# Reworked start-up and first three token groups: tensor-engine warm-up, weight piece sizes, pass split, and on-chip transposes for early tiles

A Trainium2 kernel in raw Bass for eight cores, reviewed for correctness before it was run.

## The reference

~~~python
import numpy as np
import jax
import jax.numpy as jnp
def _softmax(x, axis=-1):
    return jax.nn.softmax(x, axis=axis)
def _gelu(x):
    return jax.nn.gelu(x, approximate=True)
def _silu(x):
    return jax.nn.silu(x)
def _sigmoid(x):
    return jax.nn.sigmoid(x)
def _layernorm(x, axis=-1, eps=1e-5):
    m = jnp.mean(x, axis=axis, keepdims=True)
    v = jnp.var(x, axis=axis, keepdims=True)
    return (x - m) / jnp.sqrt(v + eps)
def _scatter_add(tgt, idx, src, axis=0):
    return tgt.at[idx].add(src)
def _segment_sum(src, seg, n):
    return jax.ops.segment_sum(src, seg, n)
kernel_name = 'mk_prb_d1_jaxref_1024_3d6b6d'
def setup_inputs(seed: int = 0):
    np.random.seed(seed)
    _w = jnp.asarray
    def _L0_attn_setup():
        import jax, jax.numpy as jnp
        import numpy as np
        D_K = 128
        key = jax.random.key(seed)
        ks = jax.random.split(key, 5)
        B, T, D = (4, 2048, 1024)
        scale = 0.02
        return {'x': jax.random.normal(ks[0], (B, T, D), dtype=jnp.float32), 'Wq': jax.random.normal(ks[1], (D, D_K), dtype=jnp.float32) * scale, 'Wk': jax.random.normal(ks[2], (D, D_K), dtype=jnp.float32) * scale, 'Wv': jax.random.normal(ks[3], (D, D_K), dtype=jnp.float32) * scale, 'Wo': jax.random.normal(ks[4], (D_K, D), dtype=jnp.float32) * scale}
    _L0_attn_in = _L0_attn_setup()
    def _L0_ffn_setup():
        import jax, jax.numpy as jnp
        import numpy as np
        B, S, D_MODEL, D_FF = (4, 2048, 1024, 4096)
        def _quantum_transform(hidden, theta, w_real, w_imag):
            imag = w_imag * jnp.sin(theta + hidden * 0.1)
            quantum_phase = jnp.cos(theta) * w_real + jnp.sin(theta) * w_imag
            return hidden + quantum_phase * imag * 0.1
        key = jax.random.key(seed)
        ks = jax.random.split(key, 8)
        return {'x': jax.random.normal(ks[0], (B, S, D_MODEL), dtype=jnp.float32), 'W1': jax.random.normal(ks[1], (D_MODEL, D_FF), dtype=jnp.float32) * (1.0 / np.sqrt(D_MODEL)), 'b1': jnp.zeros((D_FF,), dtype=jnp.float32), 'quantum_phases': jax.random.normal(ks[2], (D_FF,), dtype=jnp.float32) * (2.0 * np.pi), 'quantum_weights_real': jax.random.normal(ks[3], (D_FF,), dtype=jnp.float32) * 0.1, 'quantum_weights_imag': jax.random.normal(ks[4], (D_FF,), dtype=jnp.float32) * 0.1, 'W2': jax.random.normal(ks[5], (D_FF, D_MODEL), dtype=jnp.float32) * (1.0 / np.sqrt(D_FF)), 'b2': jnp.zeros((D_MODEL,), dtype=jnp.float32)}
    _L0_ffn_in = _L0_ffn_setup()
    _d = {
        "L0_attn_x": _L0_attn_in["x"],
        "L0_attn_Wq": _L0_attn_in["Wq"],
        "L0_attn_Wk": _L0_attn_in["Wk"],
        "L0_attn_Wv": _L0_attn_in["Wv"],
        "L0_attn_Wo": _L0_attn_in["Wo"],
        "L0_ffn_W1": _L0_ffn_in["W1"],
        "L0_ffn_b1": _L0_ffn_in["b1"],
        "L0_ffn_quantum_phases": _L0_ffn_in["quantum_phases"],
        "L0_ffn_quantum_weights_real": _L0_ffn_in["quantum_weights_real"],
        "L0_ffn_quantum_weights_imag": _L0_ffn_in["quantum_weights_imag"],
        "L0_ffn_W2": _L0_ffn_in["W2"],
        "L0_ffn_b2": _L0_ffn_in["b2"],
    }
    _x0 = _d["L0_attn_x"]
    _d["L0_attn_x"] = jax.random.normal(jax.random.fold_in(jax.random.key(seed), 1), (16, 2048, 1024), dtype=_x0.dtype)
    del _x0
    return _d
def reference(L0_attn_x, L0_attn_Wq, L0_attn_Wk, L0_attn_Wv, L0_attn_Wo, L0_ffn_W1, L0_ffn_b1, L0_ffn_quantum_phases, L0_ffn_quantum_weights_real, L0_ffn_quantum_weights_imag, L0_ffn_W2, L0_ffn_b2):
    def _L0_attn_ref(x, Wq, Wk, Wv, Wo):
        import jax, jax.numpy as jnp
        import numpy as np
        D_K = 128
        Q = x @ Wq
        K = x @ Wk
        V = x @ Wv
        d_k = Q.shape[-1]
        logits = jnp.einsum('bqd,bkd->bqk', Q, K) * d_k ** (-0.5)
        T = logits.shape[-1]
        causal = jnp.triu(jnp.ones((T, T), dtype=bool), k=1)
        logits = jnp.where(causal, -jnp.inf, logits)
        attn = jax.nn.softmax(logits, axis=-1)
        out = jnp.einsum('bqk,bkd->bqd', attn, V)
        return out @ Wo
    def _L0_ffn_ref(x, W1, b1, quantum_phases, quantum_weights_real, quantum_weights_imag, W2, b2):
        import jax, jax.numpy as jnp
        import numpy as np
        B, S, D_MODEL, D_FF = (4, 2048, 1024, 4096)
        def _quantum_transform(hidden, theta, w_real, w_imag):
            imag = w_imag * jnp.sin(theta + hidden * 0.1)
            quantum_phase = jnp.cos(theta) * w_real + jnp.sin(theta) * w_imag
            return hidden + quantum_phase * imag * 0.1
        hidden = jnp.einsum('bsd,df->bsf', x, W1) + b1
        q = _quantum_transform(hidden, quantum_phases, quantum_weights_real, quantum_weights_imag)
        act = jax.nn.relu(q)
        return jnp.einsum('bsf,fd->bsd', act, W2) + b2
    x = L0_attn_x
    xn = _layernorm(x, axis=-1)
    x = x + _L0_attn_ref(xn, L0_attn_Wq, L0_attn_Wk, L0_attn_Wv, L0_attn_Wo) + _L0_ffn_ref(xn, L0_ffn_W1, L0_ffn_b1, L0_ffn_quantum_phases, L0_ffn_quantum_weights_real, L0_ffn_quantum_weights_imag, L0_ffn_W2, L0_ffn_b2)
    return x
~~~

## The kernel before

This version passed the check below.

~~~python
import math
import numpy as np
import ml_dtypes
from contextlib import ExitStack
import concourse.bass as bass
import concourse.mybir as mybir
from concourse.bass_utils import run_bass_kernel_spmd
F32 = mybir.dt.float32
BF16 = mybir.dt.bfloat16
AF = mybir.ActivationFunctionType
ALU = mybir.AluOpType
AX = mybir.AxisListType
NCORE = 8
T = 2048
D = 1024
DK = 128
DFF = 4096
NSEQ = 2
NTOK = NSEQ * T
NCD = D // 128
NCF = DFF // 128
GT = 256
NG = NTOK // GT
GPS = T // GT
QSCALE = float(DK) ** -0.5
LNEPS = 1e-5
LAG = 5
NRB = 12
PIECES = (2, 2, 2, 2, 4, 4, 4, 4, 4, 4)
NPIECE = len(PIECES)
FIRST = [sum(PIECES[:p]) for p in range(NPIECE)]
PIECE_OF = [p for p in range(NPIECE) for _ in range(PIECES[p])]
MAGIC = 1.5 * 2.0 ** 23
PI_HI = 3.140625
PI_LO = math.pi - PI_HI
class Queue:
    def __init__(self, sem):
        self.sem = sem
        self.count = 0
        self.items = []
        self.passed = {}
    def after(self, *tokens):
        for tok in tokens:
            if tok is None:
                continue
            sem, value = tok
            if self.passed.get(sem.name, 0) >= value:
                continue
            self.passed[sem.name] = value
            self.items.append(lambda e, sem=sem, value=value: e.wait_ge(sem, value))
    def do(self, fn):
        self.items.append(fn)
    def mark(self, fn):
        self.count += 1
        self.items.append(lambda e: fn(e).then_inc(self.sem, 1))
        return (self.sem, self.count)
    def run(self, engine):
        for fn in self.items:
            fn(engine)
class Landing:
    def __init__(self, sem):
        self.sem = sem
        self.n = 0
    def start(self, queue, fn):
        self.n += 16
        queue.do(lambda e: fn(e).then_inc(self.sem, 16))
        return (self.sem, self.n)
def build_nc():
    nc = bass.Bass("TRN2", target_bir_lowering=False)
    def dram(name, shape, dt=F32, kind="ExternalInput"):
        return nc.dram_tensor(name, shape, dt, kind=kind).ap()
    x_in = dram("x", [NTOK, D])
    w1 = dram("w1", [D * DFF])
    w2 = dram("w2", [DFF * D])
    wqkv = dram("wqkv", [128, 3 * NCD * DK])
    wo = dram("wo", [DK, D])
    fpar = dram("fpar", [128, 4 * NCF])
    b2rep = dram("b2rep", [128, D])
    maskd = dram("maskd", [128, 128], BF16)
    idn = dram("idn", [128, 128], BF16)
    fcst = dram("fcst", [128, 8])
    out = dram("out", [NTOK, D], kind="ExternalOutput")
    with ExitStack() as ctx:
        def sbuf(name, shape, dt=F32):
            return ctx.enter_context(nc.sbuf_tensor(name, shape, dt))
        def psum(name, shape, dt=F32):
            return ctx.enter_context(nc.psum_tensor(name, shape, dt))
        def sem(name):
            return ctx.enter_context(nc.semaphore(name))
        W1_sb = sbuf("W1_sb", [128, NCD * DFF], BF16)
        W2_sb = sbuf("W2_sb", [128, NCF * D], BF16)
        Wqkv_sb = sbuf("Wqkv_sb", [128, 3 * NCD * DK], BF16)
        Wq_sb, Wk_sb, Wv_sb = (Wqkv_sb[:, i * NCD * DK:(i + 1) * NCD * DK]
                               for i in range(3))
        Wo_sb = sbuf("Wo_sb", [128, D], BF16)
        fp_sb = sbuf("fp_sb", [128, 4 * NCF])
        Rp_sb = sbuf("Rp_sb", [128, NCF])
        ph_sb = sbuf("ph_sb", [128, NCF])
        idn_sb = sbuf("idn_sb", [128, 128], BF16)
        mask_sb = sbuf("mask_sb", [128, 128], BF16)
        fc_sb = sbuf("fc_sb", [128, 8])
        X = [sbuf(f"X{i}", [128, D]) for i in range(5)]
        xn_tm = sbuf("xn_tm", [128, D], BF16)
        xn = [sbuf(f"xn{i}", [128, NCD * GT], BF16) for i in range(3)]
        Q_fm = sbuf("Q_fm", [128, GT], BF16)
        K_fm = sbuf("K_fm", [128, T], BF16)
        V_tm = sbuf("V_tm", [128, T], BF16)
        lg = sbuf("lg", [128, T])
        pr = sbuf("pr", [128, T], BF16)
        pT = sbuf("pT", [128, T], BF16)
        diag = sbuf("diag", [128, 128], BF16)
        o_fm = [sbuf(f"o_fm{i}", [128, GT], BF16) for i in range(2)]
        rb = [sbuf(f"rb{i}", [128, GT], BF16) for i in range(NRB)]
        ss = [sbuf(f"ss{i}", [128, GT], BF16) for i in range(2)]
        u2 = [sbuf(f"u2{i}", [128, GT]) for i in range(2)]
        bn = [sbuf(f"bn{i}", [128, 12]) for i in range(2)]
        mv = [sbuf(f"mv{i}", [128, 2]) for i in range(2)]
        rs = [sbuf(f"rs{i}", [128, 2]) for i in range(2)]
        mx = sbuf("mx", [128, 8])
        sm = [sbuf(f"sm{i}", [128, 2]) for i in range(2)]
        psO = [psum(f"psO{i}", [128, 512]) for i in range(4)]
        psW = [psum(f"psW{i}", [128, 512]) for i in range(2)]
        psA = [psum(f"psA{i}", [128, 512]) for i in range(2)]
        pe = Queue(sem("s_pe"))
        dve = Queue(sem("s_dve"))
        act = Queue(sem("s_act"))
        pool = Queue(sem("s_pool"))
        sp = Queue(sem("s_sp"))
        land = lambda name: Landing(sem(name))
        l_const = land("l_const")
        l_idn = land("l_idn")
        l_mask = land("l_mask")
        l_b2 = [land(f"l_b2_{i}") for i in range(5)]
        l_fc = land("l_fc")
        l_w1 = [land(f"l_w1_{i}") for i in range(NPIECE)]
        l_w2 = [land(f"l_w2_{i}") for i in range(NPIECE)]
        l_wqkv = land("l_wqkv")
        l_xt = land("l_xt")
        l_pt = land("l_pt")
        l_wo = land("l_wo")
        l_x = [land(f"l_x{i}") for i in range(5)]
        l_o = [[land(f"l_o{i}{h}") for h in range(2)] for i in range(5)]
        t_x = {}
        def load_x(tile, buf, *free):
            sp.after(*free)
            t_x[tile] = l_x[buf].start(sp, lambda e: e.dma_start(
                X[buf][:], x_in[tile * 128:(tile + 1) * 128, :]))
        load_x(0, 0)
        load_x(1, 1)
        load_x(2, 2)
        load_x(3, 3)
        t_const = l_const.start(act, lambda e: e.dma_start(fp_sb[:], fpar))
        t_fc = l_fc.start(act, lambda e: e.dma_start(fc_sb[:], fcst))
        t_idn = l_idn.start(act, lambda e: e.dma_start(idn_sb[:], idn))
        t_w1, t_w2 = {}, {}
        def load_w1(p):
            cols = NCD * PIECES[p] * 128
            src = w1[FIRST[p] * 128 * D:FIRST[p] * 128 * D + 128 * cols].rearrange(
                "(p c) -> p c", p=128)
            dst = W1_sb[:, FIRST[p] * D:FIRST[p] * D + cols]
            t_w1[p] = l_w1[p].start(pool, lambda e: e.dma_start(dst, src))
        def load_w2(p):
            cols = PIECES[p] * D
            src = w2[FIRST[p] * 128 * D:FIRST[p] * 128 * D + 128 * cols].rearrange(
                "(p c) -> p c", p=128)
            dst = W2_sb[:, FIRST[p] * D:FIRST[p] * D + cols]
            t_w2[p] = l_w2[p].start(pool, lambda e: e.dma_start(dst, src))
        def w1_block(c, k):
            p = PIECE_OF[c]
            at = FIRST[p] * D + (k * PIECES[p] + c - FIRST[p]) * 128
            return W1_sb[:, at:at + 128]
        load_w1(0)
        load_w2(0)
        load_w1(1)
        load_w2(1)
        b1c = fp_sb[:, 0:NCF]
        thc = fp_sb[:, NCF:2 * NCF]
        wrc = fp_sb[:, 2 * NCF:3 * NCF]
        wic = fp_sb[:, 3 * NCF:4 * NCF]
        tmp = [lg[:, i * NCF:(i + 1) * NCF] for i in range(6)]
        act.do(lambda e: e.preload_act_table_set("trig_and_small"))
        dve.after(t_const)
        k0 = dve.mark(lambda e: e.tensor_scalar(
            tmp[0], thc, 1.0 / math.pi, MAGIC, ALU.mult, ALU.add))
        dve.after(k0)
        k1 = dve.mark(lambda e: e.tensor_scalar(
            tmp[0], tmp[0], MAGIC, None, ALU.subtract))
        dve.after(k1)
        k2 = dve.mark(lambda e: e.scalar_tensor_tensor(
            tmp[1], tmp[0], -PI_HI, thc, ALU.mult, ALU.add))
        dve.after(k2)
        k3 = dve.mark(lambda e: e.scalar_tensor_tensor(
            tmp[1], tmp[0], -PI_LO, tmp[1], ALU.mult, ALU.add))
        act.after(k3, t_fc)
        act.do(lambda e: e.activation(tmp[2], tmp[1], AF.Sin))
        t_sc = act.mark(lambda e: e.activation(
            tmp[3], tmp[1], AF.Sin, bias=fc_sb[:, 0:1]))
        def phases():
            dve.after(t_sc)
            k4 = dve.mark(lambda e: e.tensor_tensor(tmp[4], tmp[3], wrc, ALU.mult))
            k5 = dve.mark(lambda e: e.tensor_tensor(tmp[5], tmp[2], wic, ALU.mult))
            dve.after(k5)
            k6 = dve.mark(lambda e: e.tensor_tensor(tmp[4], tmp[4], tmp[5], ALU.add))
            dve.after(k6)
            t_rp = dve.mark(lambda e: e.scalar_tensor_tensor(
                Rp_sb[:], tmp[4], 0.1, wic, ALU.mult, ALU.mult))
            t_ph = dve.mark(lambda e: e.scalar_tensor_tensor(
                ph_sb[:], b1c, 0.1, tmp[1], ALU.mult, ALU.add))
            return t_rp, t_ph
        bank_no = [0]
        bank_free = [None, None]
        def take_bank():
            b = bank_no[0] % 2
            bank_no[0] += 1
            return b, bank_free[b]
        t_xn = {}
        xn_buf = [g % 3 for g in range(NG)]
        t_tm_free = {}
        f1_done = {}
        ln_ix = [0]
        def ln_stats(tile, buf):
            i = ln_ix[0] % 2
            ln_ix[0] += 1
            dve.after(t_x[tile])
            dve.do(lambda e: e.bn_stats(bn[i][:, 0:6], X[buf][:, 0:512]))
            t = dve.mark(lambda e: e.bn_stats(bn[i][:, 6:12], X[buf][:, 512:1024]))
            dve.after(t)
            t = dve.mark(lambda e: e.bn_aggr(mv[i][:], bn[i][:]))
            pool.after(t)
            t = pool.mark(lambda e: e.tensor_scalar(
                rs[i][:, 0:1], mv[i][:, 1:2], LNEPS, None, ALU.add))
            pool.after(t, t_fc)
            t = pool.mark(lambda e: e.tensor_tensor(
                rs[i][:, 1:2], rs[i][:, 0:1], fc_sb[:, 1:2], ALU.pow))
            return i, t
        def ln_norm(buf, st, tm, tm_key):
            i, t = st
            dve.after(t, t_tm_free.get(tm_key))
            return dve.mark(lambda e: e.tensor_scalar(
                tm, X[buf][:], mv[i][:, 0:1], rs[i][:, 1:2],
                ALU.subtract, ALU.mult))
        def ln_transpose(tile, tm, tm_key, t_norm):
            g, tt = divmod(tile, 2)
            b, free = take_bank()
            ps = psA[b][:].bitcast(BF16)
            pe.after(t_norm, t_idn, free)
            for k in range(NCD):
                fn = lambda e, k=k: e.transpose(
                    ps[:, k * 128:(k + 1) * 128], tm[:, k * 128:(k + 1) * 128],
                    idn_sb[:])
                if k < NCD - 1:
                    pe.do(fn)
            t = pe.mark(fn)
            t_tm_free[tm_key] = t
            dve.after(t)
            dst = xn[xn_buf[g]][:].rearrange("p (k n) -> p k n", k=NCD)[
                :, :, tt * 128:(tt + 1) * 128]
            t_xn[g, tt] = bank_free[b] = dve.mark(lambda e: e.tensor_copy(
                dst, ps.rearrange("p (k n) -> p k n", k=NCD)))
        def ln_move(tile, t_norm):
            g, tt = divmod(tile, 2)
            dst = xn[xn_buf[g]][:].rearrange("p (k n) -> p k n", k=NCD)[
                :, :, tt * 128:(tt + 1) * 128]
            sp.after(t_norm, f1_done[g - 3] if g >= 3 else None)
            t_xn[g, tt] = t_tm_free["tm"] = l_xt.start(
                sp, lambda e: e.dma_start_transpose(dst, xn_tm[:]))
        t_q, t_k, t_v = {}, {}, {}
        def qk(g):
            b, free = take_bank()
            xg = xn[xn_buf[g]]
            pe.after(t_xn[g, 0], t_xn[g, 1], t_wqkv, free)
            for col, w in ((0, Wq_sb), (GT, Wk_sb)):
                for k in range(NCD):
                    fn = lambda e, k=k, col=col, w=w: e.matmul(
                        psA[b][:, col:col + GT], w[:, k * DK:(k + 1) * DK],
                        xg[:, k * GT:(k + 1) * GT], start=(k == 0),
                        stop=(k == NCD - 1), skip_group_check=True)
                    if col == 0 or k < NCD - 1:
                        pe.do(fn)
            t = pe.mark(fn)
            pos = (g % GPS) * GT
            act.after(t)
            t_q[g] = act.mark(lambda e: e.activation(
                Q_fm[:], psA[b][:, 0:GT], AF.Copy, scale=QSCALE))
            t_k[g] = bank_free[b] = act.mark(lambda e: e.copy(
                K_fm[:, pos:pos + GT], psA[b][:, GT:2 * GT]))
        def vv(g):
            b, free = take_bank()
            xg = xn[xn_buf[g]]
            pe.after(t_wqkv, free)
            for tt in range(2):
                for k in range(NCD):
                    fn = lambda e, k=k, tt=tt: e.matmul(
                        psA[b][:, tt * 128:(tt + 1) * 128],
                        xg[:, k * GT + tt * 128:k * GT + (tt + 1) * 128],
                        Wv_sb[:, k * DK:(k + 1) * DK], start=(k == 0),
                        stop=(k == NCD - 1), skip_group_check=True)
                    if tt == 0 or k < NCD - 1:
                        pe.do(fn)
            t = pe.mark(fn)
            pos = (g % GPS) * GT
            act.after(t)
            t_v[g] = bank_free[b] = act.mark(lambda e: e.copy(
                V_tm[:, pos:pos + GT], psA[b][:, 0:GT]))
        state = {"exp": None, "pt": None, "pv": None}
        t_max, t_exp, t_diag, t_pt, t_o = {}, {}, {}, {}, {}
        wo_done = {}
        seg_w = lambda J, si: min((J % 16 + 1) * 128 - si * 512, 512)
        n_seg = lambda J: (J % 16) // 4 + 1
        def logits(J, si):
            g, half = divmod(J, 2)
            w = seg_w(J, si)
            last = si == n_seg(J) - 1
            b, free = take_bank()
            pe.after(t_q[g], t_k[g], t_mask, t_idn, free)
            fn = lambda e: e.matmul(
                psA[b][:, 0:w], Q_fm[:, half * 128:(half + 1) * 128],
                K_fm[:, si * 512:si * 512 + w], start=True, stop=not last,
                skip_group_check=True)
            if last:
                pe.do(fn)
                fn = lambda e: e.matmul(
                    psA[b][:, w - 128:w], idn_sb[:], mask_sb[:], start=False,
                    stop=True, skip_group_check=True)
            t = pe.mark(fn)
            dve.after(t, state["exp"])
            t = dve.mark(lambda e: e.tensor_scalar(
                lg[:, si * 512:si * 512 + w], psA[b][:, 0:w], 1.0, None,
                ALU.mult, ALU.max, accum_out=mx[:, si:si + 1]))
            bank_free[b] = t
            if last:
                dve.after(t)
                t_max[J] = dve.mark(lambda e: e.tensor_reduce(
                    mx[:, 4:5], mx[:, 0:si + 1], AX.X, ALU.max, negate=True))
        def expo(J):
            n = (J % 16 + 1) * 128
            act.do(lambda e: e.preload_act_table_set("exp_and_others"))
            act.after(t_max[J], state["pt"])
            state["exp"] = t_exp[J] = act.mark(lambda e: e.activation(
                pr[:, 0:n], lg[:, 0:n], AF.Exp, bias=mx[:, 4:5],
                accum_out=sm[J % 2][:, 0:1]))
            act.do(lambda e: e.preload_act_table_set("trig_and_small"))
            dve.after(t_exp[J])
            t = dve.mark(lambda e: e.reciprocal(sm[J % 2][:, 1:2], sm[J % 2][:, 0:1]))
            if J >= 4:
                dve.after(t)
                state["exp"] = t_diag[J] = dve.mark(lambda e: e.tensor_scalar(
                    pr[:, 0:n], pr[:, 0:n], sm[J % 2][:, 1:2], None, ALU.mult))
                return
            dve.after(t, state["pt"])
            t_diag[J] = dve.mark(lambda e: e.tensor_scalar(
                diag[:], idn_sb[:], sm[J % 2][:, 1:2], None, ALU.mult))
        def probs_move(J):
            n = (J % 16 + 1) * 128
            dst = pT[:, 0:n].rearrange("p (c q) -> p c q", q=128)
            sp.after(t_diag[J], state["pv"])
            state["pt"] = t_pt[J, n_seg(J) - 1] = l_pt.start(
                sp, lambda e: e.dma_start_transpose(dst, pr[:, 0:n]))
        def probs_t(J, si):
            w = seg_w(J, si)
            b, free = take_bank()
            pe.after(t_diag[J], free)
            for c in range(w // 128):
                fn = lambda e, c=c: e.matmul(
                    psA[b][:, c * 128:(c + 1) * 128],
                    pr[:, si * 512 + c * 128:si * 512 + (c + 1) * 128],
                    diag[:], start=True, stop=True, skip_group_check=True)
                if c < w // 128 - 1:
                    pe.do(fn)
            state["pt"] = t = pe.mark(fn)
            act.after(t)
            t_pt[J, si] = bank_free[b] = act.mark(lambda e: e.copy(
                pT[:, si * 512:si * 512 + w], psA[b][:, 0:w]))
        def weighted(J):
            g, half = divmod(J, 2)
            qi = J % 16
            b, free = take_bank()
            pe.after(t_pt[J, n_seg(J) - 1], t_v[g], free)
            for c in range(qi + 1):
                fn = lambda e, c=c: e.matmul(
                    psA[b][:, 0:128], V_tm[:, c * 128:(c + 1) * 128],
                    pT[:, c * 128:(c + 1) * 128], start=(c == 0),
                    stop=(c == qi), skip_group_check=True)
                if c < qi:
                    pe.do(fn)
            state["pv"] = t = pe.mark(fn)
            act.after(t, wo_done[g - 2] if g >= 2 else None)
            t_o[J] = bank_free[b] = act.mark(lambda e: e.copy(
                o_fm[g % 2][:, half * 128:(half + 1) * 128], psA[b][:, 0:128]))
        passes = [(0, 0, 6), (1, 0, 10), (0, 6, 18), (1, 10, 24), (0, 18, 32),
                  (1, 24, 32)]
        passes += [(g, 0, NCF) for g in range(2, NG)]
        units = [(g, c, c == a, c == b - 1, b == NCF)
                 for g, a, b in passes for c in range(a, b)]
        NU = len(units)
        t_sin, t_stt, t_relu, t_f2 = {}, {}, {}, {}
        bank_out = [None] * 4
        res = {}
        t_res = {}
        def f1(u):
            g, c = units[u][:2]
            xg = xn[xn_buf[g]]
            pe.after(t_w1[PIECE_OF[c]], t_xn[g, 0], t_xn[g, 1], t_stt.get(u - 2))
            for k in range(NCD):
                fn = lambda e, k=k: e.matmul(
                    psW[u % 2][:, 0:GT],
                    w1_block(c, k),
                    xg[:, k * GT:(k + 1) * GT], start=(k == 0),
                    stop=(k == NCD - 1), skip_group_check=True)
                if k < NCD - 1:
                    pe.do(fn)
            t = pe.mark(fn)
            f1_done[g] = t
            act.after(t, t_ph, t_stt.get(u - 2))
            t_sin[u] = act.mark(lambda e: e.activation(
                ss[u % 2][:], psW[u % 2][:, 0:GT], AF.Sin, scale=0.1,
                bias=ph_sb[:, c:c + 1]))
            if u >= 1:
                relu(u - 1)
            dve.after(t_sin[u], t_rp)
            t_stt[u] = dve.mark(lambda e: e.scalar_tensor_tensor(
                u2[u % 2][:], ss[u % 2][:], Rp_sb[:, c:c + 1],
                psW[u % 2][:, 0:GT], ALU.mult, ALU.add))
        def relu(u):
            c = units[u][1]
            dve.after(t_stt[u], t_f2.get(u - NRB))
            t_relu[u] = dve.mark(lambda e: e.tensor_scalar(
                rb[u % NRB][:], u2[u % 2][:], b1c[:, c:c + 1], 0.0,
                ALU.add, ALU.max))
        def evict(g, i, done, final):
            tt, h = divmod(i, 2)
            xt = X[res[g][tt]]
            dve.after(done, t_res[g][tt] if final else None)
            partial[g, i] = bank_out[i] = dve.mark(lambda e: e.tensor_tensor(
                xt[:, h * 512:(h + 1) * 512], psO[i][:],
                xt[:, h * 512:(h + 1) * 512], ALU.add))
            return bank_out[i]
        def store(g, i, t):
            tt, h = divmod(i, 2)
            buf = res[g][tt]
            tile = 2 * g + tt
            sp.after(t)
            return l_o[buf][h].start(sp, lambda e: e.dma_start(
                out[tile * 128:(tile + 1) * 128, h * 512:(h + 1) * 512],
                X[buf][:, h * 512:(h + 1) * 512]))
        x_free = []
        partial = {}
        def wo_share(g):
            pe.after(t_wo, t_o[2 * g], t_o[2 * g + 1])
            for i in range(4):
                tt, h = divmod(i, 2)
                fn = lambda e, i=i, tt=tt, h=h: e.matmul(
                    psO[i][:], o_fm[g % 2][:, tt * 128:(tt + 1) * 128],
                    Wo_sb[:, h * 512:(h + 1) * 512], start=False,
                    stop=False, skip_group_check=True)
                if i < 3:
                    pe.do(fn)
            wo_done[g] = pe.mark(fn)
        def f2(us):
            g = units[us[0]][0]
            first, last, final = units[us[0]][2], units[us[-1]][3], units[us[-1]][4]
            for u in us:
                pe.after(t_relu[u], t_w2[PIECE_OF[units[u][1]]])
            for i in range(4):
                tt, h = divmod(i, 2)
                if first:
                    pe.after(bank_out[i])
                for u in us:
                    c = units[u][1]
                    fn = lambda e, i=i, tt=tt, h=h, u=u, c=c: e.matmul(
                        psO[i][:], rb[u % NRB][:, tt * 128:(tt + 1) * 128],
                        W2_sb[:, c * D + h * 512:c * D + (h + 1) * 512],
                        start=first and u == us[0], stop=last and u == us[-1],
                        skip_group_check=True)
                    if u == us[-1] and (last or i == 3):
                        done = pe.mark(fn)
                    else:
                        pe.do(fn)
                if last:
                    t = evict(g, i, done, final)
                    if final:
                        t = store(g, i, t)
                        if h == 1:
                            buf = res[g][tt]
                            x_free.append((buf, (
                                (l_o[buf][0].sem, l_o[buf][0].n), t)))
            for u in us:
                t_f2[u] = done
        plan = {}
        def at(slot, fn):
            plan.setdefault(slot, []).append(fn)
        ln_state = {}
        def take_x(tile):
            buf, free = x_free.pop(0)
            load_x(tile, buf, *free)
            return buf
        def plan_ln(g):
            base = 32 * (g - 2)
            a, b = 2 * g, 2 * g + 1
            def load(tile):
                ln_state[tile] = 4 if tile == 4 else take_x(tile)
            def stats(tile):
                ln_state[tile] = (ln_state[tile], ln_stats(tile, ln_state[tile]))
            def norm(tile):
                buf, st = ln_state[tile]
                t = ln_norm(buf, st, xn_tm[:], "tm")
                ln_state[tile] = t
                x_free.append((buf, (t,)))
            def trans(tile):
                ln_move(tile, ln_state[tile])
            if a != 4:
                at(base + 6, lambda: load(a))
            else:
                ln_state[a] = 4
            at(base + 12, lambda: stats(a))
            at(base + 13, lambda: norm(a))
            at(base + 15, lambda: load(b))
            wait = 6 if g == 3 else 0
            at(base + 18 + wait, lambda: trans(a))
            at(base + 20, lambda: stats(b))
            at(base + 23 + wait // 2, lambda: norm(b))
            at(base + 26 + wait // 3, lambda: trans(b))
        lag = {}
        def plan_tile(J, l0, e0, t0, p0):
            for si in range(n_seg(J)):
                at(l0 + si, lambda si=si: logits(J, si))
                at(t0 + 2 * (si // 2), lambda si=si: probs_t(J, si))
            at(e0, lambda: expo(J))
            at(p0, lambda: weighted(J))
            lag[e0 + 2] = lag[e0 + 3] = 3
            lag[e0 + 4] = lag[e0 + 5] = 4
        def plan_att(g):
            base = 32 * (g - 1)
            a, b = 2 * g, 2 * g + 1
            at(base + 3, lambda: qk(g))
            at(base + 4, lambda: vv(g))
            for si in range(n_seg(a)):
                at(base + 5 + si, lambda si=si: logits(a, si))
                at(base + 18 + (0, 0, 1, 2)[si], lambda si=si: logits(b, si))
            at(base + 10, lambda: expo(a))
            at(base + 22, lambda: expo(b))
            at(base + 11, lambda: probs_move(a))
            at(base + 26, lambda: weighted(a))
            at(base + 26, lambda: probs_move(b))
            at(base + 33, lambda: weighted(b))
            for s, e, left in ((12, 14, 3), (14, 18, 4), (24, 26, 3), (26, 33, 4)):
                for slot in range(base + s, base + e):
                    lag[slot] = left
        def plan_res(g):
            base = 32 * g
            def load(tt):
                res.setdefault(g, []).append(take_x(2 * g + tt))
            for tt in range(2):
                at(base + 16 + 2 * tt, lambda tt=tt: load(tt))
                at(base + 19 + 2 * tt, lambda tt=tt: add_b2(g, tt, t_x[2 * g + tt]))
            at(base + 14, lambda: wo_share(g))
        def add_b2(g, tt, *ready):
            buf = res[g][tt]
            pool.after(*ready)
            t = l_b2[buf].start(pool, lambda e: e.dma_start(
                X[buf][:], b2rep, accum_op=ALU.add))
            t_res.setdefault(g, []).append(t)
        tms = [(xn_tm[:], "tm"), (pr[:, 0:D], "p0"), (pr[:, D:2 * D], "p1"),
               (lg[:, 1024:1536].bitcast(BF16), "lg")]
        sts, norms = {}, {}
        sts[0] = ln_stats(0, 0)
        t_rp, t_ph = phases()
        sts[1] = ln_stats(1, 1)
        load_w1(2)
        load_w2(2)
        def norm(tile):
            norms[tile] = ln_norm(tile, sts[tile], *tms[tile])
        norm(0)
        norm(1)
        ln_transpose(0, *tms[0], norms[0])
        ln_transpose(1, *tms[1], norms[1])
        sp.after(norms[1])
        load_x(4, 4)
        t_mask = l_mask.start(sp, lambda e: e.dma_start(mask_sb[:], maskd))
        for tile in (2, 3):
            sts[tile] = ln_stats(tile, tile)
        load_w1(3)
        load_w2(3)
        t_wqkv = l_wqkv.start(pool, lambda e: e.dma_start(Wqkv_sb[:], wqkv))
        load_w1(4)
        load_w2(4)
        t_wo = l_wo.start(pool, lambda e: e.dma_start(Wo_sb[:], wo))
        for p in range(5, NPIECE):
            load_w1(p)
            load_w2(p)
        at(0, lambda: norm(2))
        at(1, lambda: norm(3))
        at(2, lambda: ln_transpose(2, *tms[2], norms[2]))
        at(4, lambda: ln_transpose(3, *tms[3], norms[3]))
        def first_attention():
            state["exp"] = t_rp
            dve.after(t_tm_free["lg"], t_ph)
            state["pt"] = t_tm_free["p1"]
            act.after(t_tm_free["p0"])
        res[0], res[1] = [0, 1], [2, 3]
        for tt in range(2):
            at(40, lambda tt=tt: add_b2(0, tt, partial[0, 2 * tt], partial[0, 2 * tt + 1]))
            at(50, lambda tt=tt: add_b2(1, tt, partial[1, 2 * tt], partial[1, 2 * tt + 1]))
        at(30, lambda: wo_share(0))
        at(41, lambda: wo_share(1))
        at(18, lambda: qk(0))
        at(19, lambda: vv(0))
        at(20, first_attention)
        plan_tile(0, 20, 21, 23, 24)
        plan_tile(1, 22, 25, 27, 28)
        at(27, lambda: qk(1))
        at(28, lambda: vv(1))
        plan_tile(2, 29, 30, 32, 33)
        plan_tile(3, 31, 34, 36, 37)
        for g in range(2, NG):
            plan_ln(g)
            plan_att(g)
            plan_res(g)
        pass_end = [u for u in range(NU) if units[u][3]]
        end_of = [min(e for e in pass_end if e >= u) for u in range(NU)]
        nxt = 0
        for slot in range(NU + 4):
            if slot < NU:
                f1(slot)
            elif slot == NU:
                relu(NU - 1)
            for fn in plan.pop(slot, []):
                fn()
            while nxt < NU and slot - nxt >= lag.get(slot, LAG):
                end = end_of[nxt]
                if nxt < end - 2:
                    f2([nxt])
                    nxt += 1
                elif slot >= end + 3:
                    f2(list(range(nxt, end + 1)))
                    nxt = end + 1
                else:
                    break
        assert nxt == NU and not plan
        for buf in range(5):
            for h in range(2):
                if l_o[buf][h].n:
                    sp.after((l_o[buf][h].sem, l_o[buf][h].n))
        with nc.Block() as block:
            @block.sync
            def _(e):
                sp.run(e)
            @block.gpsimd
            def _(e):
                pool.run(e)
            @block.vector
            def _(e):
                dve.run(e)
            @block.scalar
            def _(e):
                act.run(e)
            @block.tensor
            def _(e):
                pe.run(e)
    return nc
def kernel(L0_attn_x, L0_attn_Wq, L0_attn_Wk, L0_attn_Wv, L0_attn_Wo,
           L0_ffn_W1, L0_ffn_b1, L0_ffn_quantum_phases,
           L0_ffn_quantum_weights_real, L0_ffn_quantum_weights_imag,
           L0_ffn_W2, L0_ffn_b2):
    f32 = lambda a: np.ascontiguousarray(np.asarray(a, dtype=np.float32))
    x = f32(L0_attn_x)
    wq, wk, wv, wo = f32(L0_attn_Wq), f32(L0_attn_Wk), f32(L0_attn_Wv), f32(L0_attn_Wo)
    w1, w2 = f32(L0_ffn_W1), f32(L0_ffn_W2)
    b2 = f32(L0_ffn_b2)
    def by_piece(w, axes):
        return np.concatenate([np.ascontiguousarray(
            w(slice(128 * FIRST[p], 128 * (FIRST[p] + PIECES[p]))).transpose(axes)
        ).reshape(-1) for p in range(NPIECE)])
    w1r = by_piece(lambda f: w1[:, f].reshape(NCD, 128, -1), (1, 0, 2))
    w2r = by_piece(lambda f: w2[f].reshape(-1, 128, D), (1, 0, 2))
    rows = lambda w: w.reshape(NCD, 128, DK).transpose(1, 0, 2).reshape(128, NCD * DK)
    wqkv = np.ascontiguousarray(np.concatenate([rows(wq), rows(wk), rows(wv)], axis=1))
    per_feat = lambda a: f32(a).reshape(NCF, 128).T
    fpar = np.ascontiguousarray(np.concatenate(
        [per_feat(L0_ffn_b1), per_feat(L0_ffn_quantum_phases),
         per_feat(L0_ffn_quantum_weights_real),
         per_feat(L0_ffn_quantum_weights_imag)], axis=1))
    b2rep = np.ascontiguousarray(np.broadcast_to(b2.reshape(1, D), (128, D)))
    maskd = np.where(np.triu(np.ones((128, 128), dtype=bool), k=1),
                     np.float32(-1e9), np.float32(0.0)).astype(ml_dtypes.bfloat16)
    idn = np.eye(128, dtype=ml_dtypes.bfloat16)
    fcst = np.zeros((128, 8), dtype=np.float32)
    fcst[:, 0] = math.pi / 2
    fcst[:, 1] = -0.5
    nc = build_nc()
    in_maps = []
    for i in range(NCORE):
        xc = np.ascontiguousarray(x[NSEQ * i:NSEQ * (i + 1)].reshape(NTOK, D))
        in_maps.append({
            "x": xc, "w1": w1r, "w2": w2r, "wqkv": wqkv, "wo": wo,
            "fpar": fpar, "b2rep": b2rep, "maskd": maskd, "idn": idn, "fcst": fcst,
        })
    res = run_bass_kernel_spmd(nc, in_maps, core_ids=list(range(NCORE)))
    outs = [r["out"].reshape(NSEQ, T, D) for r in res.results]
    return np.ascontiguousarray(np.concatenate(outs, axis=0))
~~~

## The change

The change shortens the start of the kernel, where the engines wait for weights. The tensor engine is kept busy with throwaway matmuls, the first weight pieces are smaller, and the loads are issued in a new order. Groups 0 and 1 alternate in ten short passes, so that FFN work follows the weights as they arrive. Layer-norm tiles 4 to 7 and attention group 2 use tensor-engine transposes instead of DMA transposes, and the slot plan for early attention, layer norm and the b2 add is laid out again.

~~~diff
--- before.py
+++ after.py
@@ -25,9 +25,11 @@
 QSCALE = float(DK) ** -0.5
 LNEPS = 1e-5
 LAG = 5
 NRB = 12
-PIECES = (2, 2, 2, 2, 4, 4, 4, 4, 4, 4)
+WARM = 110
+XBAR = 4
+PIECES = (1, 1, 2, 2, 2, 2, 2, 4, 4, 4, 4, 4)
 NPIECE = len(PIECES)
 FIRST = [sum(PIECES[:p]) for p in range(NPIECE)]
 PIECE_OF = [p for p in range(NPIECE) for _ in range(PIECES[p])]
 MAGIC = 1.5 * 2.0 ** 23
@@ -144,15 +146,13 @@
         def load_x(tile, buf, *free):
             sp.after(*free)
             t_x[tile] = l_x[buf].start(sp, lambda e: e.dma_start(
                 X[buf][:], x_in[tile * 128:(tile + 1) * 128, :]))
-        load_x(0, 0)
-        load_x(1, 1)
-        load_x(2, 2)
-        load_x(3, 3)
+        t_fc = l_fc.start(act, lambda e: e.dma_start(fc_sb[:], fcst))
         t_const = l_const.start(act, lambda e: e.dma_start(fp_sb[:], fpar))
-        t_fc = l_fc.start(act, lambda e: e.dma_start(fc_sb[:], fcst))
         t_idn = l_idn.start(act, lambda e: e.dma_start(idn_sb[:], idn))
+        for tile in range(4):
+            load_x(tile, tile)
         t_w1, t_w2 = {}, {}
         def load_w1(p):
             cols = NCD * PIECES[p] * 128
             src = w1[FIRST[p] * 128 * D:FIRST[p] * 128 * D + 128 * cols].rearrange(
@@ -168,12 +168,16 @@
         def w1_block(c, k):
             p = PIECE_OF[c]
             at = FIRST[p] * D + (k * PIECES[p] + c - FIRST[p]) * 128
             return W1_sb[:, at:at + 128]
+        pool.after(t_x[0])
         load_w1(0)
         load_w2(0)
-        load_w1(1)
-        load_w2(1)
+        t_ones = dve.mark(lambda e: e.memset(diag[:], 1.0))
+        pe.after(t_ones)
+        for i in range(WARM):
+            pe.do(lambda e: e.matmul(psW[1][:, 0:128], diag[:], diag[:], start=True,
+                                     stop=True, skip_group_check=True))
         b1c = fp_sb[:, 0:NCF]
         thc = fp_sb[:, NCF:2 * NCF]
         wrc = fp_sb[:, 2 * NCF:3 * NCF]
         wic = fp_sb[:, 3 * NCF:4 * NCF]
@@ -251,9 +255,9 @@
                 if k < NCD - 1:
                     pe.do(fn)
             t = pe.mark(fn)
             t_tm_free[tm_key] = t
-            dve.after(t)
+            dve.after(t, f1_done[g - 3] if g >= 3 else None)
             dst = xn[xn_buf[g]][:].rearrange("p (k n) -> p k n", k=NCD)[
                 :, :, tt * 128:(tt + 1) * 128]
             t_xn[g, tt] = bank_free[b] = dve.mark(lambda e: e.tensor_copy(
                 dst, ps.rearrange("p (k n) -> p k n", k=NCD)))
@@ -341,9 +345,9 @@
                 accum_out=sm[J % 2][:, 0:1]))
             act.do(lambda e: e.preload_act_table_set("trig_and_small"))
             dve.after(t_exp[J])
             t = dve.mark(lambda e: e.reciprocal(sm[J % 2][:, 1:2], sm[J % 2][:, 0:1]))
-            if J >= 4:
+            if J >= 2 * (XBAR - 1):
                 dve.after(t)
                 state["exp"] = t_diag[J] = dve.mark(lambda e: e.tensor_scalar(
                     pr[:, 0:n], pr[:, 0:n], sm[J % 2][:, 1:2], None, ALU.mult))
                 return
@@ -386,10 +390,10 @@
             state["pv"] = t = pe.mark(fn)
             act.after(t, wo_done[g - 2] if g >= 2 else None)
             t_o[J] = bank_free[b] = act.mark(lambda e: e.copy(
                 o_fm[g % 2][:, half * 128:(half + 1) * 128], psA[b][:, 0:128]))
-        passes = [(0, 0, 6), (1, 0, 10), (0, 6, 18), (1, 10, 24), (0, 18, 32),
-                  (1, 24, 32)]
+        passes = [(0, 0, 3), (1, 0, 5), (0, 3, 9), (1, 5, 12), (0, 9, 16),
+                  (1, 12, 20), (0, 16, 25), (1, 20, 29), (0, 25, 32), (1, 29, 32)]
         passes += [(g, 0, NCF) for g in range(2, NG)]
         units = [(g, c, c == a, c == b - 1, b == NCF)
                  for g, a, b in passes for c in range(a, b)]
         NU = len(units)
@@ -506,21 +510,26 @@
                 t = ln_norm(buf, st, xn_tm[:], "tm")
                 ln_state[tile] = t
                 x_free.append((buf, (t,)))
             def trans(tile):
-                ln_move(tile, ln_state[tile])
-            if a != 4:
+                if tile >= 2 * XBAR:
+                    ln_move(tile, ln_state[tile])
+                else:
+                    ln_transpose(tile, xn_tm[:], "tm", ln_state[tile])
+            if a == 4:
+                ln_state[a] = 4
+            else:
                 at(base + 6, lambda: load(a))
-            else:
-                ln_state[a] = 4
-            at(base + 12, lambda: stats(a))
-            at(base + 13, lambda: norm(a))
-            at(base + 15, lambda: load(b))
-            wait = 6 if g == 3 else 0
-            at(base + 18 + wait, lambda: trans(a))
-            at(base + 20, lambda: stats(b))
-            at(base + 23 + wait // 2, lambda: norm(b))
-            at(base + 26 + wait // 3, lambda: trans(b))
+            sa, na, lb, ta, sb, nb, tb = {
+                2: (21, 22, 23, 25, 30, 31, 33), 3: (12, 13, 15, 30, 20, 31, 33),
+            }.get(g, (12, 13, 15, 18, 20, 23, 26))
+            at(base + sa, lambda: stats(a))
+            at(base + na, lambda: norm(a))
+            at(base + lb, lambda: load(b))
+            at(base + ta, lambda: trans(a))
+            at(base + sb, lambda: stats(b))
+            at(base + nb, lambda: norm(b))
+            at(base + tb, lambda: trans(b))
         lag = {}
         def plan_tile(J, l0, e0, t0, p0):
             for si in range(n_seg(J)):
                 at(l0 + si, lambda si=si: logits(J, si))
@@ -563,59 +572,63 @@
         tms = [(xn_tm[:], "tm"), (pr[:, 0:D], "p0"), (pr[:, D:2 * D], "p1"),
                (lg[:, 1024:1536].bitcast(BF16), "lg")]
         sts, norms = {}, {}
         sts[0] = ln_stats(0, 0)
+        load_w1(1)
+        load_w2(1)
+        sts[1] = ln_stats(1, 1)
         t_rp, t_ph = phases()
-        sts[1] = ln_stats(1, 1)
+        def norm(tile):
+            norms[tile] = ln_norm(tile, sts[tile], *tms[tile])
+        for tile in range(2):
+            norm(tile)
+        for tile in range(2):
+            ln_transpose(tile, *tms[tile], norms[tile])
         load_w1(2)
         load_w2(2)
-        def norm(tile):
-            norms[tile] = ln_norm(tile, sts[tile], *tms[tile])
-        norm(0)
-        norm(1)
-        ln_transpose(0, *tms[0], norms[0])
-        ln_transpose(1, *tms[1], norms[1])
-        sp.after(norms[1])
-        load_x(4, 4)
-        t_mask = l_mask.start(sp, lambda e: e.dma_start(mask_sb[:], maskd))
         for tile in (2, 3):
             sts[tile] = ln_stats(tile, tile)
-        load_w1(3)
-        load_w2(3)
-        t_wqkv = l_wqkv.start(pool, lambda e: e.dma_start(Wqkv_sb[:], wqkv))
-        load_w1(4)
-        load_w2(4)
-        t_wo = l_wo.start(pool, lambda e: e.dma_start(Wo_sb[:], wo))
-        for p in range(5, NPIECE):
+        for p in range(3, NPIECE):
             load_w1(p)
             load_w2(p)
+            if p == 5:
+                t_wqkv = l_wqkv.start(
+                    pool, lambda e: e.dma_start(Wqkv_sb[:], wqkv))
+            if p == 6:
+                t_wo = l_wo.start(pool, lambda e: e.dma_start(Wo_sb[:], wo))
+        t_mask = l_mask.start(sp, lambda e: e.dma_start(mask_sb[:], maskd))
         at(0, lambda: norm(2))
-        at(1, lambda: norm(3))
-        at(2, lambda: ln_transpose(2, *tms[2], norms[2]))
-        at(4, lambda: ln_transpose(3, *tms[3], norms[3]))
+        at(0, lambda: norm(3))
+        at(1, lambda: ln_transpose(2, *tms[2], norms[2]))
+        at(2, lambda: ln_transpose(3, *tms[3], norms[3]))
+        at(13, lambda: load_x(4, 4))
         def first_attention():
             state["exp"] = t_rp
             dve.after(t_tm_free["lg"], t_ph)
             state["pt"] = t_tm_free["p1"]
             act.after(t_tm_free["p0"])
         res[0], res[1] = [0, 1], [2, 3]
         for tt in range(2):
-            at(40, lambda tt=tt: add_b2(0, tt, partial[0, 2 * tt], partial[0, 2 * tt + 1]))
-            at(50, lambda tt=tt: add_b2(1, tt, partial[1, 2 * tt], partial[1, 2 * tt + 1]))
-        at(30, lambda: wo_share(0))
-        at(41, lambda: wo_share(1))
-        at(18, lambda: qk(0))
-        at(19, lambda: vv(0))
-        at(20, first_attention)
-        plan_tile(0, 20, 21, 23, 24)
-        plan_tile(1, 22, 25, 27, 28)
-        at(27, lambda: qk(1))
-        at(28, lambda: vv(1))
-        plan_tile(2, 29, 30, 32, 33)
-        plan_tile(3, 31, 34, 36, 37)
+            at(56, lambda tt=tt: add_b2(0, tt, partial[0, 2 * tt], partial[0, 2 * tt + 1]))
+            at(58, lambda tt=tt: add_b2(1, tt, partial[1, 2 * tt], partial[1, 2 * tt + 1]))
+        for g, slot in ((0, 20), (1, 28), (2, 37)):
+            at(slot, lambda g=g: qk(g))
+            at(slot + 1, lambda g=g: vv(g))
+        at(22, first_attention)
+        plan_tile(0, 22, 23, 27, 29)
+        plan_tile(1, 24, 27, 31, 32)
+        plan_tile(2, 33, 34, 38, 39)
+        plan_tile(3, 35, 38, 42, 43)
+        plan_tile(4, 40, 43, 47, 50)
+        plan_tile(5, 48, 54, 58, 62)
+        at(43, lambda: wo_share(0))
+        at(52, lambda: wo_share(1))
+        for slot in range(13):
+            lag[slot] = 2
         for g in range(2, NG):
             plan_ln(g)
-            plan_att(g)
+            if g >= XBAR - 1:
+                plan_att(g)
             plan_res(g)
         pass_end = [u for u in range(NU) if units[u][3]]
         end_of = [min(e for e in pass_end if e >= u) for u in range(NU)]
         nxt = 0
@@ -630,9 +643,9 @@
                 end = end_of[nxt]
                 if nxt < end - 2:
                     f2([nxt])
                     nxt += 1
-                elif slot >= end + 3:
+                elif slot >= end + min(3, lag.get(slot, LAG)):
                     f2(list(range(nxt, end + 1)))
                     nxt = end + 1
                 else:
                     break
~~~

## The check

The check is the build for the chip, then a run in the instruction-level simulator with its race detector on. The run must end, and the outputs must be finite and agree with the reference within bounds. The ways it can end:

A. it passes
B. a data race: two accesses to the same memory (SBUF, PSUM or DRAM) that nothing orders, a PSUM bank conflict among them
C. a semaphore race: a wait that different increments can meet, or an increment or clear that is not ordered with a wait and can change what the wait sees
D. deadlock or hang: instructions wait on each other for ever, whether the build finds the cycle, the simulator stops, or the run times out
E. NaN or inf turns up in an output or on the way
F. wrong values: finite, but they differ from the reference by more than the check allows
G. a read of memory that was never written or still holds another tile's data, or an access out of bounds
H. the build refuses the kernel: no space, an operand or instruction that the hardware rules do not allow, or a check of the builder such as low-precision accumulation
I. the chip stops the program with an error

## The review, before the run

**Deadlock.** Every `after` takes a token that an earlier emission returned, and each queue runs in emission order. A wait cycle cannot form. What remains is a token missing when it is looked up, or an outdated one, so the slots were traced.

**Pass split and psO (least trusted).** `wo_share` uses `start=False`, so it must fall inside an open pass of its own group. The ten passes cover units 0-2, 3-7, 8-13, 14-20, 21-27, 28-35, 36-44, 45-53, 54-60 and 61-63, 64 in all.
- Running the `lag` table by hand, `f2` issues units 36 and 37 at slot 40 and 38 at slot 41. Units 42-44 close that pass at slot 47. `wo_share(0)` at slot 43 is inside it.
- Unit 45 goes at slot 50, 46 at 51, and 51-53 close at slot 56. `wo_share(1)` at slot 52 is inside.
- `wo_share(2)` at slot 78 follows unit 64 at slot 69.
- Each new pass waits `bank_out[i]` before its `start=True`. By the Trainium skill (PSUM — Partial Sum Buffer) that start clears the bank's written bits, so this placement is what matters.

**b2 add.** At slot 56 `partial[0, ·]` comes from the eviction at slot 47; the final eviction of group 0 is at slot 63. At slot 58 `partial[1, ·]` comes from slot 56; the final is at 66. Both finals wait `t_res[g][tt]`.

**Lag 2.** `relu(u)` is emitted in `f1(u + 1)`, so `t_relu` exists when slot − u = 2. The batch rule `end + min(3, lag)` gives end + 2, also enough. The ring `NRB = 12` needs `f2(v)` by slot v + 12; the largest lag is about 6.

**Warm-up.** `diag` is set by a DVE memset and PE waits `t_ones`. The first rewrite, in `expo(0)`, waits `state["pt"]`, the PE mark of tile 2's transposes, which follows all 110 matmuls. psW[1] has no reader until unit 1, which overwrites it on the same engine. The Trainium skill (TensorE: Matmul & The Clock Gate) says matmuls complete in program order.

**Layer norm, tiles 4-7.** xn[2] is fresh for group 2. Group 3 overwrites xn[0] at slots 62 and 65, after group 0's last `f1` at slot 60, so `f1_done[0]` is final. It also covers `qk(0)` and `vv(0)`. `xn_tm` alternates norm and transpose (22/25, 31/33, 45/62, 63/65), with `t_tm_free` waited each time. The bn, mv and rs pairs alternate without overlap.

**X buffers.** Buffer 4 is freed at slots 22, 31, 45 and 63, and taken at 23, 38, 47 and 70. Buffers 0 and 1 return at slot 63, 2 and 3 at 66. No pop finds an empty list, and each reload waits the norm or the stores.

**Attention 0-5.**
- Q_fm is rewritten at 28 and 37, after logits at 24 and 35 on PE; `act.after(t)` orders them.
- lg: each tile's logits follow the previous `expo`.
- pr and diag: `probs_t(0)` and `expo(1)` share slot 27, `probs_t(2)` and `expo(3)` share 38. In both, `probs_t` is registered first, so `state["pt"]` is current.
- pT: `weighted` at 29, 32, 39, 43, 50, 62 precedes the next write at 31, 38, 42, 47, 58, 75.
- o_fm[0]: `weighted(4)` at 50 finds `wo_done[0]` from 43.
- The diag branch serves J < 6, matching `g >= XBAR - 1` for `plan_att`.

**Weights and setup.** PIECES sums to 32; host packing and `w1_block` share the tables. `t_wqkv`, `t_wo` and `t_mask` are assigned before the slot loop. About 57 semaphores are used. SBUF is unchanged. Moving `phases()` after `ln_stats(1)` keeps its waits.

**Tail.** The last batch goes at slot 514 of 0-515, and the largest planned slot is 501, so the closing assert holds.

**Numerics.** More partial evictions add in fp32, and tiles 4 and 5 use the arithmetic tiles 0-3 already used.

Chances: A 0.89, B 0.04, C 0.01, D 0.01, E 0.01, F 0.02, G 0.01, H 0.01, I 0.00.

Forecast: A.

## The result

The version passed the check. It also gave the right result on a Trainium2 chip.

## Which parts matter

Each of these was run through the same check:

- the change without its part at lines 148 to 175 (from `load_x(0, 0)`) of the kernel before: failed with a data race ("RaceCondition: Single-core race (core 0) / WRITE(W1_sb) without proper synchronization with prior op WRITE(W1_sb) that updates l_w1_1 to 16, but this WRITE only waited on l_w1_1 >= 0. Both are SDMA packets (numbered per (queue, engine) ring, over the whole run, in the order their producers registered them): prior is packets on SWDGE queue 0 (qPoolDynamic) engines 0,1,2,3,4,5,6,7,8,9,10,11,12,13,14,15 (#2 on engine 0); current is packets on SWDGE queue 0 (qPoolDynamic) engines 0,1,2,3,4,5,6,7,8,9,10,11,12,13,14,15 (#4 on engine 0): same ring (engine 0), b")

## Why

The one run with a part left out concerns the weight loads. The changed code starts each piece once. `load_w1(0)` sits in the opening section, `load_w1(1)` after `sts[0] = ln_stats(0, 0)`, `load_w1(2)` after the first transposes, and `for p in range(3, NPIECE):` starts the rest.

With the opening section put back as it was, the old `load_w1(1)` ran as well as the new one. Both write the same columns of W1_sb. The waits that `pool.after` puts between them, in `ln_stats(0, 0)`, are on DVE, Pool and fcst tokens, not on the first load's semaphore. The report says this: the second write "only waited on l_w1_1 >= 0", on the same ring as the first. Sharing a queue did not order them. That run also dropped the warm-up, `pool.after(t_x[0])` and the new order of the opening loads, but the message names only the double write. It says nothing about whether those parts are needed.

The other places rest on the code and the pass.

**b2 add against evictions.** Only a final eviction waits for the b2 DMA: `dve.after(done, t_res[g][tt] if final else None)`. So the add must come after the last non-final eviction of its group. Counting the lag table, group 0 evicts at slot 47 and finally at 63, with the add at 56. Group 1 evicts at 56 and finally at 66, with the add at 58. Left at the old slots 40 and 50, each add would have been followed by a non-final eviction that did not wait for it, and both read and write the same X buffer. Not run.

**Wo matmuls in psO.** `wo_share` uses `start=False`, so it must fall inside an open pass of its own group. Group 0's pass over units 36-44 is open from slot 40 to 47, and `wo_share(0)` is at 43. Group 1's pass over units 45-53 is open from 50 to 56, and `wo_share(1)` is at 52. At the old slot 41, `wo_share(1)` would have been emitted before weighted(3) at 43. Its lookup of `t_o[3]` would have failed while the kernel was being built. Not run.

**Early closing of passes.** With lag 2, `min(3, lag.get(slot, LAG))` lets a pass end two slots after its last unit. `relu(u)` is emitted by `f1(u + 1)`, so `t_relu[u]` already exists. A lag of 0 would look up a missing token.

**Warm-up.** PE waits `t_ones` before it reads diag. diag is next written in `expo(0)`, which names `state["pt"]`; `Queue.after` drops that wait, because DVE has already waited for later PE marks. `first_attention` sets `state["pt"]` to `t_tm_free["p1"]`, the PE mark of tile 2's transposes. That mark stands after all the warm-up matmuls in the PE queue, so it covers them although they carry no mark. Unit 1 rewrites psW[1] with a start flag on the same engine.

**xn reuse for group 3.** Tiles 6 and 7 overwrite xn[0] at slots 62 and 65; group 0's last `f1` is at slot 60. The line `dve.after(t, f1_done[g - 3] if g >= 3 else None)` names that token, but `Queue.after` drops it, because `t` is a later value of the same semaphore. The order therefore comes from `t`, the transposes' own mark behind that `f1` in PE order.

**Matched branches.** `J >= 2 * (XBAR - 1)` and `g >= XBAR - 1` both switch at tile 6. If only one had moved, a tile would have taken the scaled pr and the diag transpose together, or neither scaling. Not run.

The evidence does not settle which of the other parts are needed. No run shown isolates the slots, the split or the warm-up.

## On a chip

The run on a Trainium2 chip also gave the right result, so the values are not left open for that run. Speed is: the warm-up matmuls aim at the clock gate that the Trainium skill describes (TensorE: Matmul & The Clock Gate), and nothing shown measures whether they pay.

## The review in hindsight

The forecast was right. What decided it was working the `lag` table slot by slot, which put both Wo shares inside open passes of their own groups and both b2 adds between the last non-final eviction and the final one. These are the placements that the new pass split could most easily have upset.

There is one real gap. Under "Weights and setup" the review checked that "PIECES sums to 32" and that packing and `w1_block` share tables, but never counted how often each piece is loaded. The run with a part left out failed on exactly that, a second `load_w1(1)`. Listing the load calls would have closed it: piece 0, piece 1, piece 2, then the loop from 3.

A smaller one: the review leaned on `f1_done[0]` for the reuse of xn[0]. `Queue.after` skips that token, and the transposes' own mark gives the order. The conclusion stands.

## What to carry to other kernels

When DMA starts are moved to a new place, list every start and check that no destination is written a second time without a wait on the first write's completion. A leftover start raced with the new one here although both sat on one queue and ring, in line with the Trainium skill (DMA: Bandwidth & Descriptors), where one engine or queue does not order two DMAs and the ordering a kernel author has is the completion semaphore. When a hand-made slot plan is laid out again, recompute when each accumulation pass opens and closes, and place every `start=False` matmul and every unguarded update against those slots.
